# A change to a kernel

A Trainium2 kernel in raw Bass. Each change is traced through the code before it is run; then its result is given, and at the end why.

## The inputs

From the reference program:

~~~python
kernel_name = 'mk_xattn_ffn_d1_seqx_r4_22b2cf'
~~~

The reference program's inputs, by name, type and shape:

~~~text
x: float32 [16, 256, 256]
ctx_1024: float32 [16, 120, 256]
L0_xattn_Wq: float32 [256, 256]
L0_xattn_bq: float32 [256]
L0_xattn_Wk: float32 [256, 256]
L0_xattn_bk: float32 [256]
L0_xattn_Wv: float32 [256, 256]
L0_xattn_bv: float32 [256]
L0_ffn_Wr: float32 [8, 256]
L0_ffn_br: float32 [8]
L0_ffn_W1: float32 [8, 1024, 256]
L0_ffn_b1: float32 [8, 1024]
L0_ffn_W2: float32 [8, 256, 1024]
L0_ffn_b2: float32 [8, 256]
L0_ffn_ln_w: float32 [256]
L0_ffn_ln_b: float32 [256]
~~~

## The kernel

This version passes the check below. Parts that the changes do not touch are left out, as marked.

~~~python
from contextlib import ExitStack
import concourse.bass as bass
from concourse import mybir
F32 = mybir.dt.float32
F16 = mybir.dt.float16
BF16 = mybir.dt.bfloat16
I32 = mybir.dt.int32
U32 = mybir.dt.uint32
ALU = mybir.AluOpType
ACT = mybir.ActivationFunctionType
AX = mybir.AxisListType
P = 128
EPS_LN = 1e-5
EPS_FFN = 1e-12
W_SCALE = 64.0
def at_least(eng, sem, n):
    if not (isinstance(n, int) and n <= 0):
        eng.wait_ge(sem, n)
def alone(eng, sem, n, tally):
    if not (isinstance(n, int) and n <= 0):
        eng.wait_ge(sem, n)
        eng.sem_inc(tally, 1)
def build(nc, x, ctx_in, Wq, bq, Wk, bk, Wv, bv, Wr, br, W1, b1, W2, b2, ln_w, ln_b, out):
    NB, SQ, D = x.shape
    SK = ctx_in.shape[1]
    E, FF, _ = W1.shape
    KD = D // P
    KF = FF // P
    TJ = SQ // P
    NT = NB * TJ
    TOK = NB * SQ
    TOPK = 2
    TB = 2
    BT = TB * P
    BLOCKS = TOPK * TOK // BT + E - 1
    PER_EXPERT = TOK // BT
    TABLE = E * PER_EXPERT + E
    UNITS = TABLE * TB
    SCALE = float(D) ** -0.5
    assert KD == 2 and TJ == 2 and NB == 2 * E and BLOCKS % 2 == 1 and SK <= P
    slot_table = nc.dram_tensor("slot_table", (UNITS * P, 2), I32).ap()
    tokens_dram = nc.dram_tensor("tokens_dram", (TOK, D), F32).ap()
    expert_rows = nc.dram_tensor("expert_rows", (TOPK * TOK + UNITS * P, D), F32).ap()
# ... lines 44 to 52 left out
    with ExitStack() as stack:
        def sb(name, shape, dt=F32):
            return stack.enter_context(nc.sbuf_tensor(name, shape, dt))
        def sem(name):
            return stack.enter_context(nc.semaphore(name))
        def sem2(name):
            return [sem(f"{name}{i}") for i in range(2)]
        WE = KF * D
        w1hi = sb("w1hi", [P, E * WE], F16)
# ... lines 62 to 67 left out
        before = sb("before", [P, P], BF16)
# ... lines 69 to 71 left out
        minus_half = sb("minus_half", [P, 2, TJ])
        ids = sb("ids", [P, NT * TOPK, 2], I32)
        mt = sb("mt", [P, KD, D])
        wv_ext = sb("wv_ext", [P, KD, D + 1])
# ... lines 76 to 80 left out
        b1t = sb("b1t", [P, E * KF])
        stage = [sb(f"stage{i}", [P, KF * D]) for i in range(2)]
        late_lo = w2lo[:, (E - 2) * WE:].bitcast(F32)
        late_hi = w2hi[:, (E - 2) * WE:].bitcast(F32)
# ... lines 85 to 90 left out
        PADS = -(-UNITS // P)
        pad_rows = [late_hi[:, 1024 + 2 * P * i:1024 + 2 * P * (i + 1)].bitcast(I32).rearrange("p (q c) -> p q c", c=2)
                    for i in range(PADS)]
        ctx_sb = [sb(f"ctx_sb{i}", [P, D]) for i in range(2)]
# ... lines 95 to 102 left out
        xnt = sb("xnt", [P, KD, SQ])
        work = sb("work", [P, KD * SQ + 2 * KD * SK + 2 * D + 2 * SK + TJ * SK + TJ * P])
        cut = [0]
        def piece(rows, cols):
            cut[0] += cols
            return work[0:rows, cut[0] - cols:cut[0]]
        xn2t = piece(P, KD * SQ).rearrange("p (k q) -> p k q", k=KD)
        ctxt = piece(P, KD * SK).rearrange("p (k s) -> p k s", k=KD)
# ... lines 111 to 113 left out
        top = sb("top", [P, TJ])
        neg = sb("neg", [P, TJ])
        probs = piece(P, TJ * SK).rearrange("p (j s) -> p j s", j=TJ)
        psum_p = sb("psum_p", [P, TJ])
        rinv = sb("rinv", [P, TJ])
        pt = piece(SK, TJ * P).rearrange("p (j q) -> p j q", j=TJ)
        lg = sb("lg", [P, TJ, E])
        mx = sb("mx", [P, TJ, E])
        ix = sb("ix", [P, TJ, E], U32)
        ixf = sb("ixf", [P, TJ, TOPK])
        oh = sb("oh", [P, TJ, TOPK, E])
        chosen = sb("chosen", [P, TJ, E], BF16)
        seen = sb("seen", [P, E], BF16)
        slot_e = sb("slot_e", [P, TJ, E])
        prod = sb("prod", [P, TJ, TOPK, E])
        slotf = sb("slotf", [P, TJ * TOPK])
        slots = [sb(f"slots{i}", [P, TJ * TOPK], I32) for i in range(2)]
        rows_now = [sb(f"rows_now{i}", [P, TJ * TOPK, 2], I32) for i in range(2)]
        vals = sb("vals", [P, NB, TJ, TOPK])
        gate = sb("gate", [P, NB, TJ, TOPK])
        gexp = stage[0][:, 900:900 + NT]
        gsum = stage[0][:, 950:950 + NT]
        jota = sb("jota", [P, BLOCKS])
        passed = stage[0][:, 0:BLOCKS * E].rearrange("p (t e) -> p t e", e=E)
        skipped = stage[0][:, 1024:1024 + BLOCKS * E].rearrange("p (t e) -> p t e", e=E)
        endb = [stage[0][:, 320 + E * i:320 + E * (i + 1)] for i in range(4)]
        cnt, nblk_i = (stage[0][:, 400 + E * i:400 + E * (i + 1)].bitcast(I32) for i in range(2))
        nblk = stage[0][:, 400 + 2 * E:400 + 3 * E]
        eidf = stage[0][:, 600:600 + BLOCKS]
        firstf = stage[0][:, 700:700 + BLOCKS]
        rowf = stage[0][:, 800:800 + BLOCKS]
        eid = sb("eid", [P, BLOCKS], I32)
        woff = sb("woff", [1, BLOCKS], I32)
        row = sb("row", [1, BLOCKS], I32)
        idx_all = work[:, E * D:E * D + 2 * TB * BLOCKS].bitcast(I32).rearrange("p (t j c) -> p t j c", j=TB, c=2)
        gidx = [sb(f"gidx{i}", [P, TB], I32) for i in range(2)]
        sidx = [sb(f"sidx{i}", [P, TB], I32) for i in range(2)]
        b1s = [sb(f"b1s{i}", [P, KF]) for i in range(2)]
        b2_bc = work[:, 0:E * D]
        lnw_bc, lnb_bc = ctx_sb[0], ctx_sb[1]
        lnb_parts = ctx_sb[1][0:3, 0:D // 2].bitcast(BF16)
        lnb_split = [stage[1][0:3, D * i:D * i + D // 2].bitcast(BF16) for i in range(3)]
        lnb_rest = [stage[1][0:3, D * i:D * (i + 1)] for i in range(3, 7)]
        xg, y_sb = xn, xn2
        xparts = xnt[:, :, :].rearrange("p k q -> p (k q)").bitcast(F16).rearrange("p (i k q) -> p i k q", i=2, k=KD)
        xhi, xlo = xparts[:, 0, :, :], xparts[:, 1, :, :]
        h32 = stage[0][:, :]
        hhi = stage[1][:, 0:KF * P].bitcast(F16)
        hlo = stage[1][:, KF * P:2 * KF * P].bitcast(F16)
        def by_batch(t):
            return t[:, :].bitcast(F32).rearrange("p (b j d) -> p b j d", b=NB, j=TJ)
        first, second = by_batch(w1hi), by_batch(w2lo)
        w1lo_f = w1lo[:, :].bitcast(F32).rearrange("p (n d) -> p n d", d=D)
# ... lines 167 to 174 left out
        bank = [stack.enter_context(nc.psum_tensor(f"bank{i}", [P, 512], F32)) for i in range(8)]
# ... lines 176 to 189 left out
        HB = len(f_h)
# ... lines 191 to 260 left out
        out_mm = sem("out_mm")
        stats3 = sem("stats3")
        rn3_ready = sem("rn3_ready")
        zn_ready = sem("zn_ready")
        zw_ready = sem("zw_ready")
        o_ready = sem("o_ready")
        stored = sem2("stored")
        norm_self = sem("norm_self")
        tally_dve = sem("tally_dve")
        tally_pool = sem("tally_pool")
        stats_self = sem("stats_self")
        max_self = sem("max_self")
        top_self = sem("top_self")
        slot_self = sem("slot_self")
        z_self = sem("z_self")
        block = stack.enter_context(nc.Block())
        N_SMALL = 6
        PEEL = 8
        GROUPS = 3
        LATE = 4
        ROUTED = 64
        def group_of(t, project, i):
            if project is not None and i < GROUPS:
                m, p = project
                return GROUPS * (2 * m + p) + i, (i + p) % 2, p, p, m, i
            if isinstance(t, int) and NB < t <= NB + LATE:
                r = t - NB - 1
                return GROUPS * NB + 4 * r + i, i % 2, r % 2, r // 2, 4 * (r % 2) + i, GROUPS
            return None
        def steps(eng, step, last):
            def one(m, u):
                back = []
                for d in range(6):
                    t = 2 * m + u
                    inside = not isinstance(t, int) or 0 <= t - d < NB
                    back.append((m - (d + 1 - u) // 2, (u + d) % 2) if inside else None)
                step(2 * m + u, u, *back)
            for t in range(PEEL):
                one(t // 2, t % 2)
            with eng.Fori(PEEL // 2, NB // 2) as m:
                one(m, 0)
                one(m, 1)
            for t in range(NB, NB + last):
                one(t // 2, t % 2)
        @block.sync
        def _(sp):
            def load_rows_in(m, p):
                b = 2 * m + p
                at_least(sp, x_loaded[p], 16 * m)
                sp.dma_start(x1[:, bass.ds(b, 1), :, :].rearrange("p a j d -> p (a j) d"), x_v[:, bass.ds(b, 1), :, :].rearrange("p a j d -> p (a j) d")).then_inc(x_loaded[p], 16)
                at_least(sp, ctxt_mm, b - 1)
                sp.dma_start(ctx_sb[p][0:SK, :], ctx_v[:, bass.ds(b, 1), :].rearrange("p a d -> p (a d)")).then_inc(ctx_loaded[p], 16)
            def load_weights(m, p):
                b = 2 * m + p
                at_least(sp, w_mm, GROUPS * (b - 1))
                if p:
                    dst = stage[1][:, :].rearrange("p (k f) -> p k f", k=KD)[:, :, 0:GROUPS * 2 * P]
                    src = w2_v[:, bass.ds(m, 1), :, 0:GROUPS * 2 * P]
                else:
                    dst = stage[0][:, 0:GROUPS * 2 * D].rearrange("p (c d) -> p c d", d=D)
                    src = w1_v[:, bass.ds(m, 1), 0:GROUPS * 2, :]
                sp.dma_start(dst, src.rearrange("p a c d -> p (a c) d")).then_inc(w_loaded[p], 16)
            def load_late(r):
                sp.wait_ge(w_mm, GROUPS * (NB - 1) if r == 0 else GROUPS * NB + 4 * (r - 1))
                e = slice(4 * (r % 2), 4 * (r % 2) + 4)
                if r < 2:
                    dst = stage[r % 2][:, :].rearrange("p (e c d) -> p e c d", e=4, d=D)
                    src = w1_v[:, e, GROUPS * 2:, :]
                else:
                    dst = stage[r % 2][:, :].rearrange("p (e k f) -> p e k f", e=4, k=KD)
                    src = w2_v[:, e, :, GROUPS * 2 * P:]
                for a in range(4):
                    ins = sp.dma_start(dst[:, a], src[:, a]).then_inc(w_loaded[r % 2], 16)
            for w, src in enumerate((Wq, Wk, Wv)):
                sp.dma_start(wqkv[:, w, :, :], src.rearrange("(k p) d -> p k d", p=P)).then_inc(proj_w_loaded, 16)
            with nc.allow_non_contiguous_dma(reason="two short bias columns"):
                sp.dma_start(bqk[:, 0, :], bq.rearrange("(k p) -> p k", p=P)).then_inc(small_loaded, 16)
                sp.dma_start(bqk[:, 1, :], bk.rearrange("(k p) -> p k", p=P)).then_inc(small_loaded, 16)
            sp.dma_start(wr_in, Wr).then_inc(small_loaded, 16)
            sp.dma_start(b1_in, b1.rearrange("e (c p) -> (e c) p", p=P)).then_inc(small_loaded, 16)
            sp.dma_start(bv_bc[:, :], bv.partition_broadcast(P)).then_inc(small_loaded, 16)
            sp.dma_start(br_bc[:, :], br.partition_broadcast(P)).then_inc(small_loaded, 16)
            load_rows_in(0, 0)
            load_weights(0, 0)
            load_rows_in(0, 1)
            sp.wait_ge(consts_pool, 1)
            for i in range(PADS):
                n = min(P, UNITS - i * P)
                sp.dma_start(table_v[i * P:i * P + n, :], pad_rows[i][0:n].rearrange("p q c -> p (q c)")).then_inc(table_blank, 16)
            load_weights(0, 1)
            def step(t, u, measure, project, attend, renorm, route, publish):
                ahead = measure is not None and not (isinstance(t, int) and t < 2)
                if ahead:
                    load_rows_in(*measure)
                if isinstance(t, int) and NB <= t < NB + LATE:
                    load_late(t - NB)
                if route is not None:
                    mr, pr = route
                    r = 2 * mr + pr
                    sp.wait_ge(xn2_ready, r + 1)
                    sp.dma_start(tok_v[:, bass.ds(r, 1), :, :].rearrange("p a j d -> p (a j) d"), xn2[pr][:, :, :]).then_inc(xn2_stored[pr], 16)
                if ahead:
                    load_weights(*measure)
            steps(sp, step, 4)
            sp.wait_ge(ctxt_mm, NB)
            sp.dma_start(lnb_bc[:, :], ln_b.partition_broadcast(P)).then_inc(shift_loaded, 16)
            for p in range(2):
                sp.wait_ge(published[p], ROUTED * NB // 2)
            sp.wait_ge(blocks_ready, 1)
            def load_rows(m, p):
                j = 2 * m + p
                at_least(sp, idx_loaded[p], 16 * m)
                r = sp.value_load(row[0:1, bass.ds(j, 1)], min_val=0, max_val=TABLE - 1)
                sp.dma_start(idx_all[:, bass.ds(j, 1), :, :].rearrange("p a j c -> p (a j c)"),
                             slot_table[bass.ds(r * BT, BT), :].rearrange("(p j) c -> p (j c)", j=TB)).then_inc(idx_loaded[p], 16)
            for p in range(2):
                load_rows(0, p)
            sp.dma_start(b2_bc, b2.rearrange("e d -> (e d)").partition_broadcast(P)).then_inc(late_loaded, 16)
            sp.dma_start(lnw_bc[:, :], ln_w.partition_broadcast(P)).then_inc(late_loaded, 16)
            with sp.Fori(1, BLOCKS // 2) as m:
                load_rows(m, 0)
                load_rows(m, 1)
            load_rows(BLOCKS // 2, 0)
            sp.wait_ge(y_mm, HB * BLOCKS)
            sp.wait_ge(scattered[0], 16 * TB * (BLOCKS // 2 + 1))
            sp.wait_ge(scattered[1], 16 * TB * (BLOCKS // 2))
            def load_pair(m, p):
                at_least(sp, rows_loaded[p], 32 * m)
                for dst, src in ((first, first_v), (second, second_v)):
                    sp.dma_start(dst[:, bass.ds(2 * m + p, 1), :, :].rearrange("p a j d -> p (a j) d"),
                                 src[:, bass.ds(2 * m + p, 1), :, :].rearrange("p a j d -> p (a j) d")).then_inc(rows_loaded[p], 16)
# ... lines 392 to 400 left out
        def _(pool):
# ... lines 402 to 417 left out
            nc.gpsimd.iota(slot0[:, :], [[TOK, E]], base=0, channel_multiplier=0, allow_small_or_imprecise_dtypes=True)
            nc.gpsimd.iota(jota[:, :], [[1, BLOCKS]], base=0, channel_multiplier=0, allow_small_or_imprecise_dtypes=True)
            nc.gpsimd.iota(ids[:, :, 0], [[P, NT], [0, TOPK]], base=0, channel_multiplier=1)
            nc.gpsimd.iota(ids[:, :, 1], [[P, NT], [TOK, TOPK]], base=0, channel_multiplier=1).then_inc(consts_pool, 1)
            tick = [1]
            def then_self(ins):
                tick[0] += 1
                ins.then_inc(pool_self, 1)
                pool.wait_ge(pool_self, tick[0])
            def norm(count, mean, var, nmu, ve, half, scale, shift, eps, ready):
                nc.gpsimd.tensor_scalar(nmu, mean, -1.0, None, ALU.mult)
                nc.gpsimd.tensor_scalar(ve, var, eps, None, ALU.add).then_inc(norm_self, 1)
                pool.wait_ge(norm_self, 2 * count + 1)
                nc.gpsimd.tensor_tensor(scale, ve, half, ALU.pow).then_inc(norm_self, 1)
                pool.wait_ge(norm_self, 2 * count + 2)
                nc.gpsimd.tensor_tensor(shift, nmu, scale, ALU.mult).then_inc(ready, 1)
            def step(t, u, measure, project, attend, renorm, route, publish):
                if measure is not None or renorm is not None:
                    w = slice(0 if measure is not None else 1, 2 if renorm is not None else 1)
                    at_least(pool, xn_ready, min(t - 1, NB) if isinstance(t, int) else t - 1)
                    at_least(pool, xn2_ready, t - 4)
                    alone(pool, stats_ready, t + 1, tally_pool)
# ... lines 440 to 446 left out
                if publish is not None:
                    m, p = publish
                    b = 2 * m + p
                    n = TJ * TOPK
                    if isinstance(b, int) and b == 0:
                        pool.wait_ge(table_blank, 16 * PADS)
                    at_least(pool, published[p], ROUTED * m)
# ... lines 454 to 475 left out
            def give(m, p):
                j = 2 * m + p
                at_least(pool, scattered[p], 16 * TB * m)
                nc.gpsimd.tensor_copy(sidx[p][:, :], idx_all[:, bass.ds(j, 1), :, 1].rearrange("p a j -> p (a j)")).then_inc(sidx_ready, 1)
                pool.wait_ge(sidx_ready, j + 1)
                alone(pool, y_ready, j + 1, tally_pool)
                for t in range(TB):
                    nc.gpsimd.indirect_dma_start(
                        out=expert_rows, out_offset=bass.IndirectOffsetOnAxis(ap=sidx[p][:, t:t + 1], axis=0),
                        in_=y_sb[p][:, t, :], in_offset=None).then_inc(scattered[p], 16)
# ... lines 486 to 494 left out
            give(0, 1)
            with pool.Fori(1, BLOCKS // 2 - 1) as m:
                fetch(m + 1, 1)
                give(m, 0)
                fetch(m + 2, 0)
                give(m, 1)
            m = BLOCKS // 2 - 1
            give(m, 0)
            give(m, 1)
            give(m + 1, 0)
            def finish(m, p):
                b = 2 * m + p
                at_least(pool, zn_ready, b - 1)
                alone(pool, rn3_ready, b, tally_pool)
                alone(pool, stats3, b + 1, tally_pool)
                norm(NB + 3 + b, mv3[p][:, :, 0], mv3[p][:, :, 1], nmu[0][:, 0, :], ve[0][:, 0, :], minus_half[:, 0, :],
                     rn3[p][:, 0, :], rn3[p][:, 1, :], EPS_FFN, rn3_ready)
            def affine(m, p):
                b = 2 * m + p
                pool.wait_ge(zn_ready, b + 1)
                at_least(pool, o_ready, b - 1)
                nc.gpsimd.tensor_tensor(zw_sb[p], zn_sb[p], lnw_bc[:, :].unsqueeze(1).to_broadcast([P, TJ, D]),
                                        ALU.mult).then_inc(zw_ready, 1)
# ... lines 518 to 531 left out
        def _(pe):
# ... lines 533 to 545 left out
            for c in range(KD):
                nc.tensor.transpose(bank[4][:, c * E:(c + 1) * E], wr_in[:, c * P:(c + 1) * P], ident[0:E, 0:E])
            nc.tensor.transpose(bank[4][:, 64:64 + E * KF], b1_in, ident[0:E * KF, 0:E * KF]).then_inc(setup_mm, 1)
            pe.wait_ge(bq_spread, 1)
            for c in range(KD):
                for k in range(KD):
                    nc.tensor.matmul(bank[5][:, c:c + 1], wk[:, k, c * P:(c + 1) * P], bqk[:, 0, k:k + 1],
                                     start=(k == 0), stop=(k == KD - 1))
            for c in range(KD):
                for k in range(KD):
                    nc.tensor.matmul(bank[5][:, 2 + c:3 + c], wq[:, k, c * P:(c + 1) * P], bqk[:, 1, k:k + 1],
                                     start=(k == 0), stop=(k == KD - 1))
            for k in range(KD):
                ins = nc.tensor.matmul(bank[5][:, 4:5], bq_rep[:, k, :], bqk[:, 1, k:k + 1],
                                       start=(k == 0), stop=(k == KD - 1))
            ins.then_inc(setup_mm, 2)
            pe.wait_ge(setup_ev, 5)
            def transpose_group(t, project, i):
                if group_of(t, project, i) is None:
                    return
                n, w, p, second_w, e, g = group_of(t, project, i)
                if i == 0:
                    pe.wait_ge(w_loaded[p], 16 * (e + 1) if project is not None else 16 * (E + 4 * (second_w + 1)))
                at_least(pe, wlo_ready, n - 1)
                for q in range(4):
                    c, k = q // 2, q % 2
                    if project is not None:
                        c += 2 * g
                        col = k * FF + c * P if second_w else c * D + k * P
                    else:
                        col = i * 4 * P + (k * 2 * P + c * P if second_w else c * D + k * P)
                    ins = nc.tensor.transpose(b_w[w][:, q * P:(q + 1) * P], stage[p][:, col:col + P], ident[:, :])
                ins.then_inc(w_mm, 1)
            def turned(out, src, count):
                for k in range(KD):
                    for j in range(TJ):
                        ins = nc.tensor.transpose(out[:, k, j * P:(j + 1) * P], src[:, j, k * P:(k + 1) * P], ident[:, :])
                ins.then_inc(count, 1)
            def step(t, u, measure, project, attend, renorm, route, publish):
                if attend is not None:
                    ma, pa = attend
                    a = 2 * ma + pa
                    pe.wait_ge(xnt_ready, a + 1)
                    pe.wait_ge(kt_ready, a + 1)
                    pe.wait_ge(v_ready, a + 1)
                    at_least(pe, pt_ready, a)
                    for j in range(TJ):
                        for k in range(KD):
                            nc.tensor.matmul(b_s[:, j, :], xnt[:, k, j * P:(j + 1) * P], kt[:, k, :],
                                             start=(k == 0), stop=False)
                        ins = nc.tensor.matmul(b_s[:, j, :], ones[0:SK, :], s_diag[pa], start=False, stop=True)
# ... lines 597 to 606 left out
                if route is not None:
                    mr, pr = route
                    r = 2 * mr + pr
                    pe.wait_ge(xn2_ready, r + 1)
                    pe.wait_ge(xnt_ready, min(t - 1, NB) if isinstance(t, int) else t - 1)
                    turned(b_x, xn2[pr], x2t_mm)
                if publish is not None:
# ... lines 614 to 644 left out
                if route is not None:
                    pe.wait_ge(xn2t_ready, r + 1)
                    at_least(pe, slot_self, 5 * r - 4)
                    for j in range(TJ):
                        for k in range(KD):
                            ins = nc.tensor.matmul(b_lg[:, j, :], xn2t[:, k, j * P:(j + 1) * P], wrt[:, k, :],
                                                   start=(k == 0), stop=(k == KD - 1))
                    ins.then_inc(lg_mm, 1)
                if attend is not None:
                    pe.wait_ge(pt_ready, a + 1)
                    at_least(pe, x1_ready, a)
                    for j in range(TJ):
                        ins = nc.tensor.matmul(b_o[:, j, :], pt[:, j, :], v_sb[pa], start=True, stop=True)
                    ins.then_inc(o_mm, 1)
                transpose_group(t, project, 2)
                transpose_group(t, project, 3)
            steps(pe, step, 5)
            pe.wait_ge(seen_ready, NB)
            pe.wait_ge(slots_ready, NB)
            nc.tensor.matmul(bank[5][:, 0:E], ones_bf[:, :], seen[:, :], start=True, stop=True).then_inc(count_mm, 1)
            pe.wait_ge(xn2t_ready, NB)
            pe.wait_ge(wlo_ready, GROUPS * NB + 4 * LATE)
            pe.wait_ge(blocks_ready, 1)
            def turn(m, p):
                j = 2 * m + p
                pe.wait_ge(gathered[p], 16 * TB * (m + 1))
                at_least(pe, xlo_ready, j)
                for k in range(KD):
                    for t in range(TB):
                        ins = nc.tensor.transpose(f_x[:, k, t * P:(t + 1) * P], xg[p][:, t, k * P:(k + 1) * P], ident[:, :])
                ins.then_inc(xg_mm, 1)
            def weights_at(m, p):
                return pe.value_load(woff[0:1, bass.ds(2 * m + p, 1)], min_val=0, max_val=(E - 1) * WE)
            def up(m, p, at, after):
                j = 2 * m + p
                pe.wait_ge(xlo_ready, j + 1)
                for c in range(KF):
                    q = c // 2
                    dst = f_h[q][:, (c % 2) * BT:(c % 2 + 1) * BT]
                    if c % 2 == 0:
                        at_least(pe, gelu_ready, HB * (j - 1) + q + 1)
                    if c == KF - 3:
                        later = weights_at(*after)
                    for k in range(KD):
                        col = bass.ds(at + (c * D + k * P), P)
                        nc.tensor.matmul(dst, w1hi[:, col], xhi[:, k, :], start=(k == 0), stop=False)
                        nc.tensor.matmul(dst, w1hi[:, col], xlo[:, k, :], start=False, stop=False)
                        ins = nc.tensor.matmul(dst, w1lo[:, col], xhi[:, k, :], start=False, stop=(k == KD - 1))
                    if c % 2 == 1:
                        ins.then_inc(h_mm, 1)
                return later
            def down(m, p, at, after=None, turned=None):
                j = 2 * m + p
                later = None
                at_least(pe, y_ready, j)
                for c in range(KF):
                    if c == KF // 2 and turned is not None:
                        turn(*turned)
                    if c % 2 == 0:
                        pe.wait_ge(split_ready, HB * j + c // 2 + 1)
                    if c == KF - 3 and after is not None:
                        later = weights_at(*after)
                    col = bass.ds(at + c * D, D)
                    for t in range(TB):
                        h = slice(c * BT + t * P, c * BT + (t + 1) * P)
                        nc.tensor.matmul(f_y[t], hhi[:, h], w2hi[:, col], start=(c == 0), stop=False)
                        nc.tensor.matmul(f_y[t], hhi[:, h], w2lo[:, col], start=False, stop=False)
                        ins = nc.tensor.matmul(f_y[t], hlo[:, h], w2hi[:, col], start=False, stop=(c == KF - 1))
                    if c % 2 == 1:
                        ins.then_inc(y_mm, 1)
                return later
            def pair(m):
                at = up(m, 1, weights_at(m, 1), (m, 0))
                at = down(m, 0, at, (m + 1, 0), turned=(m + 1, 0))
                at = up(m + 1, 0, at, (m, 1))
                down(m, 1, at, turned=(m + 1, 1))
            LAST = BLOCKS // 2 - 1
# ... lines 722 to 731 left out
            down(LAST + 1, 0, weights_at(LAST + 1, 0))
            pe.wait_ge(gelu_ready, HB * BLOCKS)
            pe.wait_ge(shift_split, 1)
            def sum_up(m, p):
                b = 2 * m + p
                at_least(pe, o_ready, b - 1)
                for j in range(TJ):
                    nc.tensor.matmul(b_out[p][:, j, :], ident[:, :], x1[:, bass.ds(b, 1), j, :].rearrange("p a d -> p (a d)"),
                                     start=True, stop=False)
                    ins = nc.tensor.matmul(b_out[p][:, j, :], ones_bf[0:3, :], lnb_parts, start=False, stop=True)
                ins.then_inc(out_mm, 1)
# ... lines 743 to 748 left out
        def _(act):
            act.wait_ge(setup_mm, 2)
            for c in range(KD):
                nc.scalar.copy(mt[:, c, :], bank[c][:, 0:D])
                ins = nc.scalar.copy(wv_ext[:, c, 0:D], bank[2 + c][:, 0:D])
            ins.then_inc(setup_ev, 1)
            act.wait_ge(setup_mm, 3)
            nc.scalar.copy(wrt[:, :, :], bank[4][:, 0:KD * E].rearrange("p (k e) -> p k e", k=KD))
            nc.scalar.copy(b1t[:, :], bank[4][:, 64:64 + E * KF]).then_inc(setup_ev, 1)
            act.wait_ge(setup_mm, 5)
            nc.scalar.copy(wv_ext[:, :, D], bank[5][:, 0:2])
            nc.scalar.copy(g_col[:, :], bank[5][:, 2:4])
            nc.scalar.copy(c_col[:, :], bank[5][:, 4:5]).then_inc(setup_ev, 1)
            act.wait_ge(setup_ev, 3)
            nc.scalar.activation(ident_c[:, :], ident[:, :], ACT.Identity, scale=c_col[:, 0:1]).then_inc(setup_ev, 2)
            act.wait_ge(setup_ev, 5)
            act.wait_ge(table_blank, 16 * PADS)
            def high_part(t, project, i):
                if group_of(t, project, i) is None:
                    return
                n, w, p, second_w, e, g = group_of(t, project, i)
                act.wait_ge(w_mm, n + 1)
                dst = w2hi if second_w else w1hi
                nc.scalar.activation(dst[:, bass.ds(e * WE + g * 512, 512)], b_w[w], ACT.Copy,
                                     scale=W_SCALE).then_inc(whi_ready, 1)
            def normalised(out, batch, u, which, done):
                for j in range(TJ):
                    ins = nc.scalar.activation(out[:, j, :], x1[:, bass.ds(batch, 1), j, :].rearrange("p a d -> p (a d)"),
                                               ACT.Identity, bias=rn[u][:, which, 1, j:j + 1], scale=rn[u][:, which, 0, j:j + 1])
                ins.then_inc(done, 1)
            def step(t, u, measure, project, attend, renorm, route, publish):
                if project is not None:
                    m, p = project
                    b = 2 * m + p
                    act.wait_ge(ctxt_mm, b + 1)
                    nc.scalar.copy(ctxt[:, :, :], b_ctxt).then_inc(ctxt_ready, 1)
                if route is not None:
                    mr, pr = route
                    r = 2 * mr + pr
                    act.wait_ge(x2t_mm, r + 1)
                    at_least(act, lg_mm, r)
                    nc.scalar.copy(xn2t[:, :, :], b_x).then_inc(xn2t_ready, 1)
                if attend is not None:
# ... lines 792 to 797 left out
                    ins.then_inc(exp_ready, 1)
                high_part(t, project, 0)
                if project is not None:
                    act.wait_ge(xt_mm, b + 1)
# ... lines 802 to 806 left out
                    ins.then_inc(kt_ready, 1)
                if attend is not None:
                    act.wait_ge(pt_mm, a + 1)
                    nc.scalar.copy(pt[:, :, :], b_pt).then_inc(pt_ready, 1)
                high_part(t, project, 1)
                if measure is not None:
                    mn, pn = measure
                    act.wait_ge(rn_ready, t + 1)
                    at_least(act, xt_mm, t - 1)
                    normalised(xn[pn], 2 * mn + pn, u, 0, xn_ready)
                high_part(t, project, 2)
                if renorm is not None:
                    ms, ps = renorm
                    n = 2 * ms + ps
                    act.wait_ge(rn_ready, t + 1)
                    at_least(act, x2t_mm, n - 1)
                    at_least(act, xn2_stored[ps], 16 * ms)
                    normalised(xn2[ps], n, u, 1, xn2_ready)
                high_part(t, project, 3)
            steps(act, step, 5)
            act.wait_ge(gate_diff, 1)
            nc.scalar.activation(gexp, gexp, ACT.Exp).then_inc(gate_exp, 1)
            nc.scalar.activation(c_col[:, :], c_col[:, :], ACT.Gelu)
            def x_high(m, p):
                j = 2 * m + p
                act.wait_ge(xg_mm, j + 1)
                at_least(act, h_mm, HB * j)
                nc.scalar.copy(xhi, f_x).then_inc(xhi_ready, 1)
            def gelu(m, p, q):
                j = 2 * m + p
                act.wait_ge(h_mm, HB * j + q + 1)
                if q == 0:
                    act.wait_ge(b1_staged, j + 1)
                at_least(act, split_ready, HB * (j - 1) + q + 1)
                for c in (2 * q, 2 * q + 1):
                    ins = nc.scalar.activation(h32[:, c * BT:(c + 1) * BT], f_h[q][:, (c % 2) * BT:(c % 2 + 1) * BT],
                                               ACT.Gelu, bias=b1s[p][:, c:c + 1], scale=1.0 / W_SCALE)
                ins.then_inc(gelu_ready, 1)
            def ahead(m1, p1, m2, p2):
                for q in range(HB):
                    gelu(m1, p1, q)
                x_high(m2, p2)
            x_high(0, 0)
            ahead(0, 0, 0, 1)
            ahead(0, 1, 1, 0)
            ahead(1, 0, 1, 1)
            with act.Fori(1, BLOCKS // 2 - 1) as m:
                ahead(m, 1, m + 1, 0)
                ahead(m + 1, 0, m + 1, 1)
            m = BLOCKS // 2 - 1
            ahead(m, 1, m + 1, 0)
            for q in range(HB):
                gelu(m + 1, 0, q)
            act.wait_ge(h_mm, HB * BLOCKS)
            act.wait_ge(rn2_kept, NB)
            def again(m, p):
                b = 2 * m + p
                at_least(act, z_ready, b - 1)
                for j in range(TJ):
                    ins = nc.scalar.activation(xf_sb[p][:, j, :], x1[:, bass.ds(b, 1), j, :].rearrange("p a d -> p (a d)"), ACT.Identity,
                                               bias=rn2[:, bass.ds(b, 1), 1, j], scale=rn2[:, bass.ds(b, 1), 0, j])
                ins.then_inc(xf_ready, 1)
            def normal(m, p):
                b = 2 * m + p
                act.wait_ge(rn3_ready, b + 1)
                at_least(act, zw_ready, b - 1)
                for j in range(TJ):
                    ins = nc.scalar.activation(zn_sb[p][:, j, :], z_sb[p][:, j, :], ACT.Identity,
                                               bias=rn3[p][:, 1, j:j + 1], scale=rn3[p][:, 0, j:j + 1])
                ins.then_inc(zn_ready, 1)
            def store(m, p):
                b = 2 * m + p
                act.wait_ge(o_ready, b + 1)
                act.dma_start(out_v[:, bass.ds(b, 1), :, :].rearrange("p a j d -> p (a j) d"), o_sb[p]).then_inc(stored[p], 16)
# ... lines 881 to 891 left out
                    normal(m, p)
                    store(m - 1, p)
            m = NB // 2 - 1
            for p in range(2):
                normal(m, p)
                store(m - 1, p)
            for p in range(2):
                store(m, p)
        @block.vector
        def _(dve):
            tick = [0]
            def chain(ins):
                tick[0] += 1
                ins.then_inc(dve_self, 1)
                dve.wait_ge(dve_self, tick[0])
            dve.wait_ge(small_loaded, 16 * N_SMALL)
            nc.vector.tensor_copy(bq_rep, bqk[:, 0, :].unsqueeze(2).to_broadcast([P, KD, P])).then_inc(bq_spread, 1)
            def low_part(t, project, i):
                if group_of(t, project, i) is None:
                    return
                n, w, p, second_w, e, g = group_of(t, project, i)
                dve.wait_ge(whi_ready, n + 1)
                hi, lo = (w2hi, w2lo) if second_w else (w1hi, w1lo)
                col = bass.ds(e * WE + g * 512, 512)
                nc.vector.scalar_tensor_tensor(out=lo[:, col], in0=b_w[w], scalar=W_SCALE, in1=hi[:, col],
                                               op0=ALU.mult, op1=ALU.subtract).then_inc(wlo_ready, 1)
            def rows_of(batch, j):
                return x1[:, bass.ds(batch, 1), j, :].rearrange("p a d -> p (a d)")
            def step(t, u, measure, project, attend, renorm, route, publish):
                m, p = project or (0, 0)
                ma, pa = attend or (0, 0)
                mr, pr = route or (0, 0)
                mk, pk = publish or (0, 0)
                b, a, r, k = 2 * m + p, 2 * ma + pa, 2 * mr + pr, 2 * mk + pk
                if attend is not None:
                    dve.wait_ge(s_mm, a + 1)
                    nc.vector.tensor_reduce(top[:, :], b_s, AX.X, ALU.max).then_inc(max_self, 1)
                if attend is not None:
                    dve.wait_ge(max_self, 2 * a + 1)
                    nc.vector.tensor_scalar(neg[:, :], top[:, :], -SCALE, None, ALU.mult).then_inc(max_ready, 1)
                measured = [(w, 2 * z[0] + z[1]) for w, z in enumerate((measure, renorm)) if z is not None]
# ... lines 933 to 947 left out
                if publish is not None:
                    dve.wait_ge(slot_self, 5 * k + 2)
                    nc.vector.tensor_tensor(seen[:, :], seen[:, :], chosen[:, 1, :], ALU.add).then_inc(seen_ready, 1)
                    for j in range(TJ):
                        ins = nc.vector.tensor_tensor(prod[:, j, :, :], oh[:, j, :, :],
                                                      slot_e[:, j, :].unsqueeze(1).to_broadcast([P, TOPK, E]), ALU.mult)
                        ins.then_inc(slot_self, 1)
# ... lines 955 to 960 left out
                if publish is not None:
                    dve.wait_ge(slot_self, 5 * k + 4)
                    nc.vector.tensor_reduce(slotf[:, :], prod[:, :, :, :].rearrange("p j k e -> p (j k) e"), AX.X, ALU.add).then_inc(slot_self, 1)
                low_part(t, project, 0)
                if publish is not None:
                    at_least(dve, published[pk], ROUTED * mk)
                    dve.wait_ge(slot_self, 5 * k + 5)
                    nc.vector.tensor_copy(slots[pk][:, :], slotf[:, :]).then_inc(slots_ready, 1)
                if project is not None:
                    dve.wait_ge(v_mm, b + 1)
                    if isinstance(b, int) and b == 0:
                        dve.wait_ge(setup_ev, 5)
                    nc.vector.tensor_tensor(v_sb[p], b_v[:, 0:D], bv_bc[0:SK, :], ALU.add)
# ... lines 974 to 978 left out
                if route is not None:
                    dve.wait_ge(lg_mm, r + 1)
                    nc.vector.tensor_tensor(lg[:, :, :], b_lg, br_bc[:, :].unsqueeze(1).to_broadcast([P, TJ, E]), ALU.add).then_inc(top_self, 1)
                low_part(t, project, 1)
                if route is not None:
                    alone(dve, top_self, 5 * r + 1, tally_dve)
# ... lines 985 to 994 left out
                if route is not None:
# ... lines 996 to 1001 left out
                    nc.vector.tensor_copy(ixf[:, :, :], ix[:, :, 0:TOPK]).then_inc(top_self, 1)
                low_part(t, project, 2)
                if route is not None:
                    dve.wait_ge(top_self, 5 * r + 4)
                    nc.vector.tensor_tensor(oh[:, :, :, :].rearrange("p j k e -> p (j k) e"),
                                            iota8[:, :].unsqueeze(1).to_broadcast([P, TJ * TOPK, E]),
                                            ixf[:, :, :].rearrange("p j k -> p (j k)").unsqueeze(2).to_broadcast([P, TJ * TOPK, E]),
                                            ALU.is_equal).then_inc(top_self, 1)
                if route is not None:
                    dve.wait_ge(top_self, 5 * r + 5)
                    nc.vector.tensor_tensor(chosen[:, :, :], oh[:, :, 0, :], oh[:, :, 1, :], ALU.add).then_inc(chosen_ready, 1)
                low_part(t, project, 3)
            steps(dve, step, 5)
            dve.wait_ge(count_mm, 1)
            chain(nc.vector.tensor_scalar(cnt, bank[5][:, 0:E], float(BT - 1), None, ALU.add))
            chain(nc.vector.tensor_scalar(nblk_i, cnt, BT.bit_length() - 1, None, ALU.arith_shift_right))
            chain(nc.vector.tensor_copy(nblk, nblk_i))
            chain(nc.vector.tensor_copy(endb[0], nblk))
            for s, d in enumerate((1, 2, 4)):
                nc.vector.tensor_copy(endb[s + 1][:, 0:d], endb[s][:, 0:d])
                chain(nc.vector.tensor_tensor(endb[s + 1][:, d:E], endb[s][:, d:E], endb[s][:, 0:E - d], ALU.add))
            ends = endb[3].unsqueeze(1).to_broadcast([P, BLOCKS, E])
            chain(nc.vector.tensor_tensor(passed, ends, jota[:, :].unsqueeze(2).to_broadcast([P, BLOCKS, E]), ALU.is_le))
            nc.vector.tensor_reduce(eidf, passed[:, :, 0:E - 1], AX.X, ALU.add)
            chain(nc.vector.tensor_tensor(skipped[:, :, 0:E - 1], passed[:, :, 0:E - 1],
                                          nblk[:, 0:E - 1].unsqueeze(1).to_broadcast([P, BLOCKS, E - 1]), ALU.mult))
            nc.vector.tensor_copy(eid[:, :], eidf)
            nc.vector.tensor_scalar(woff[:, :], eidf[0:1, :], float(WE), None, ALU.mult)
            chain(nc.vector.tensor_reduce(firstf, skipped[:, :, 0:E - 1], AX.X, ALU.add))
            chain(nc.vector.scalar_tensor_tensor(out=rowf, in0=eidf, scalar=float(PER_EXPERT), in1=jota[:, :],
                                                 op0=ALU.mult, op1=ALU.add))
            chain(nc.vector.tensor_tensor(firstf, rowf, firstf, ALU.subtract))
            nc.vector.tensor_copy(row[:, :], firstf[0:1, :]).then_inc(blocks_ready, 1)
            v2 = vals[:, :, :, :].rearrange("p b j k -> p (b j) k")
            g2 = gate[:, :, :, :].rearrange("p b j k -> p (b j) k")
            nc.vector.tensor_tensor(gexp, v2[:, :, 1], v2[:, :, 0], ALU.subtract).then_inc(gate_diff, 1)
            dve.wait_ge(gate_exp, 1)
            chain(nc.vector.tensor_scalar(gsum, gexp, 1.0, None, ALU.add))
            chain(nc.vector.reciprocal(g2[:, :, 0], gsum))
            nc.vector.tensor_tensor(g2[:, :, 1], gexp, g2[:, :, 0], ALU.mult)
            dve.wait_ge(shift_loaded, 16)
            left = lnb_bc[0:3, :]
            for i in range(3):
                chain(nc.vector.tensor_copy(lnb_split[i], left))
                if i < 2:
                    chain(nc.vector.tensor_tensor(lnb_rest[i], left, lnb_split[i], ALU.subtract))
                    left = lnb_rest[i]
            chain(nc.vector.tensor_scalar(lnb_rest[2], lnb_split[0], ident[0:3, 0:1], None, ALU.mult))
            chain(nc.vector.scalar_tensor_tensor(out=lnb_rest[3], in0=lnb_split[1], scalar=ident[0:3, 1:2], in1=lnb_rest[2],
                                                 op0=ALU.mult, op1=ALU.add))
            nc.vector.scalar_tensor_tensor(out=lnb_parts, in0=lnb_split[2], scalar=ident[0:3, 2:3], in1=lnb_rest[3],
                                           op0=ALU.mult, op1=ALU.add).then_inc(shift_split, 1)
            def x_low(m, p):
                j = 2 * m + p
                dve.wait_ge(xhi_ready, j + 1)
                nc.vector.tensor_tensor(xlo, f_x, xhi, ALU.subtract).then_inc(xlo_ready, 1)
            def split(m, p, parts=range(HB)):
                j = 2 * m + p
                for q in parts:
                    s = slice(q * 2 * BT, (q + 1) * 2 * BT)
                    dve.wait_ge(gelu_ready, HB * j + q + 1)
                    at_least(dve, y_mm, HB * (j - 1) + q + 1)
                    nc.vector.tensor_copy(hhi[:, s], h32[:, s]).then_inc(hhi_ready, 1)
                    dve.wait_ge(hhi_ready, HB * j + q + 1)
                    nc.vector.tensor_tensor(hlo[:, s], h32[:, s], hhi[:, s], ALU.subtract).then_inc(split_ready, 1)
            def y_out(m, p):
                j = 2 * m + p
                e = dve.value_load(eid[0:1, bass.ds(j, 1)], min_val=0, max_val=E - 1)
                dve.wait_ge(y_mm, HB * (j + 1))
                at_least(dve, scattered[p], 16 * TB * m)
                for t in range(TB):
                    ins = nc.vector.scalar_tensor_tensor(out=y_sb[p][:, t, :], in0=f_y[t], scalar=1.0 / W_SCALE,
                                                         in1=b2_bc[:, bass.ds(e * D, D)], op0=ALU.mult, op1=ALU.add)
                ins.then_inc(y_ready, 1)
            def ahead(m1, p1, m2, p2):
                split(m1, p1, range(HB // 2))
                x_low(m2, p2)
                split(m1, p1, range(HB // 2, HB))
# ... lines 1080 to 1086 left out
            y_out(0, 1)
            with dve.Fori(1, BLOCKS // 2 - 1) as m:
                ahead(m, 1, m + 1, 0)
                y_out(m, 0)
                ahead(m + 1, 0, m + 1, 1)
                y_out(m, 1)
            m = BLOCKS // 2 - 1
            ahead(m, 1, m + 1, 0)
            y_out(m, 0)
# ... lines 1096 to 1116 left out
            def measure_z(m, p):
                alone(dve, z_ready, 2 * m + p + 1, tally_dve)
                for j in range(TJ):
                    ins = nc.vector.bn_aggr(mv3[p][:, j, :], st3[p][:, j, :])
                ins.then_inc(stats3, 1)
            def finish(m, p):
                b = 2 * m + p
                dve.wait_ge(zw_ready, b + 1)
                dve.wait_ge(out_mm, b + 1)
                at_least(dve, stored[p], 16 * m)
                nc.vector.tensor_tensor(o_sb[p], b_out[p], zw_sb[p], ALU.add).then_inc(o_ready, 1)
# ... lines 1128 to 1140 left out
_INS = ['x', 'ctx_1024', 'L0_xattn_Wq', 'L0_xattn_bq', 'L0_xattn_Wk', 'L0_xattn_bk', 'L0_xattn_Wv', 'L0_xattn_bv',
        'L0_ffn_Wr', 'L0_ffn_br', 'L0_ffn_W1', 'L0_ffn_b1', 'L0_ffn_W2', 'L0_ffn_b2', 'L0_ffn_ln_w', 'L0_ffn_ln_b']
_OUTS = [((16, 256, 256), 'float32')]
def kernel(**inputs):
# ... lines 1145 to 1150 left out
    for name in _INS:
        a = _np.ascontiguousarray(inputs[name])
        arrays[f"in_{name}_dram"] = a
        args.append(nc.dram_tensor(f"in_{name}_dram", a.shape, _mybir.dt.from_np(a.dtype), kind="ExternalInput").ap())
    for i, (shape, dtype) in enumerate(_OUTS):
        dt = _mybir.dt.from_np(_np.dtype(dtype))
        args.append(nc.dram_tensor(f"out_{i}_dram", shape, dt, kind="ExternalOutput").ap())
    build(nc, *args)
    r = _run(nc, [arrays], core_ids=[0])
    got = tuple(r.results[0][f"out_{i}_dram"] for i in range(len(_OUTS)))
    return got[0]
~~~

## The check

Each version is built for the chip and then run in the instruction-level simulator with its race detector on. The run must end, and the outputs must be finite and agree with the reference within bounds. A version can fail by a data race, a semaphore race, a deadlock, NaN or inf, wrong values, a read of memory that it has not written, or a refusal by the build. The simulator fills memory that was never written with NaN and refuses most reads of bytes that still belong to an earlier tile.

## Change 1, to the kernel above

~~~diff
--- before.py
+++ after.py
@@ -131,17 +131,17 @@
         rows_now = [sb(f"rows_now{i}", [P, TJ * TOPK, 2], I32) for i in range(2)]
         vals = sb("vals", [P, NB, TJ, TOPK])
         gate = sb("gate", [P, NB, TJ, TOPK])
-        gexp = stage[0][:, 900:900 + NT]
-        gsum = stage[0][:, 950:950 + NT]
+        gexp = prod[:, :, :, :].rearrange("p j k e -> p (j k e)")[:, 0:NT]
+        gsum = oh[:, :, :, :].rearrange("p j k e -> p (j k e)")[:, 0:NT]
         jota = sb("jota", [P, BLOCKS])
-        passed = stage[0][:, 0:BLOCKS * E].rearrange("p (t e) -> p t e", e=E)
-        skipped = stage[0][:, 1024:1024 + BLOCKS * E].rearrange("p (t e) -> p t e", e=E)
-        endb = [stage[0][:, 320 + E * i:320 + E * (i + 1)] for i in range(4)]
-        cnt, nblk_i = (stage[0][:, 400 + E * i:400 + E * (i + 1)].bitcast(I32) for i in range(2))
-        nblk = stage[0][:, 400 + 2 * E:400 + 3 * E]
-        eidf = stage[0][:, 600:600 + BLOCKS]
-        firstf = stage[0][:, 700:700 + BLOCKS]
-        rowf = stage[0][:, 800:800 + BLOCKS]
+        passed = work[:, 0:BLOCKS * E].rearrange("p (t e) -> p t e", e=E)
+        skipped = work[:, 1024:1024 + BLOCKS * E].rearrange("p (t e) -> p t e", e=E)
+        endb = [work[:, 320 + E * i:320 + E * (i + 1)] for i in range(4)]
+        cnt, nblk_i = (work[:, 400 + E * i:400 + E * (i + 1)].bitcast(I32) for i in range(2))
+        nblk = work[:, 400 + 2 * E:400 + 3 * E]
+        eidf = work[:, 600:600 + BLOCKS]
+        firstf = work[:, 700:700 + BLOCKS]
+        rowf = work[:, 800:800 + BLOCKS]
         eid = sb("eid", [P, BLOCKS], I32)
         woff = sb("woff", [1, BLOCKS], I32)
         row = sb("row", [1, BLOCKS], I32)
@@ -278,15 +278,25 @@
         PEEL = 8
         GROUPS = 3
         LATE = 4
+        SLOT = 2
         ROUTED = 64
         def group_of(t, project, i):
             if project is not None and i < GROUPS:
                 m, p = project
-                return GROUPS * (2 * m + p) + i, (i + p) % 2, p, p, m, i
-            if isinstance(t, int) and NB < t <= NB + LATE:
-                r = t - NB - 1
-                return GROUPS * NB + 4 * r + i, i % 2, r % 2, r // 2, 4 * (r % 2) + i, GROUPS
-            return None
+                return GROUPS * (2 * m + p) + i, (i + p) % 2, p, p, m, i, i == 0
+            if not isinstance(t, int) or t <= NB:
+                return None
+            if t > NB + 4:
+                r = t - NB - 4
+            elif i == SLOT:
+                r, i = 0, t - NB - 1
+            else:
+                return None
+            return GROUPS * NB + 4 * r + i, i % 2, r % 2, r // 2, 4 * (r % 2) + i, GROUPS, i == 0
+        def late_groups(do):
+            for r in range(1, LATE):
+                for i in range(4):
+                    do(NB + 4 + r, None, i)
         def steps(eng, step, last):
             def one(m, u):
                 back = []
@@ -352,7 +362,7 @@
                 ahead = measure is not None and not (isinstance(t, int) and t < 2)
                 if ahead:
                     load_rows_in(*measure)
-                if isinstance(t, int) and NB <= t < NB + LATE:
+                if isinstance(t, int) and NB <= t < NB + 2:
                     load_late(t - NB)
                 if route is not None:
                     mr, pr = route
@@ -362,6 +372,8 @@
                 if ahead:
                     load_weights(*measure)
             steps(sp, step, 4)
+            for r in range(2, LATE):
+                load_late(r)
             sp.wait_ge(ctxt_mm, NB)
             sp.dma_start(lnb_bc[:, :], ln_b.partition_broadcast(P)).then_inc(shift_loaded, 16)
             for p in range(2):
@@ -563,8 +575,8 @@
             def transpose_group(t, project, i):
                 if group_of(t, project, i) is None:
                     return
-                n, w, p, second_w, e, g = group_of(t, project, i)
-                if i == 0:
+                n, w, p, second_w, e, g, starts = group_of(t, project, i)
+                if starts:
                     pe.wait_ge(w_loaded[p], 16 * (e + 1) if project is not None else 16 * (E + 4 * (second_w + 1)))
                 at_least(pe, wlo_ready, n - 1)
                 for q in range(4):
@@ -573,7 +585,7 @@
                         c += 2 * g
                         col = k * FF + c * P if second_w else c * D + k * P
                     else:
-                        col = i * 4 * P + (k * 2 * P + c * P if second_w else c * D + k * P)
+                        col = (e % 4) * 4 * P + (k * 2 * P + c * P if second_w else c * D + k * P)
                     ins = nc.tensor.transpose(b_w[w][:, q * P:(q + 1) * P], stage[p][:, col:col + P], ident[:, :])
                 ins.then_inc(w_mm, 1)
             def turned(out, src, count):
@@ -662,6 +674,7 @@
             pe.wait_ge(seen_ready, NB)
             pe.wait_ge(slots_ready, NB)
             nc.tensor.matmul(bank[5][:, 0:E], ones_bf[:, :], seen[:, :], start=True, stop=True).then_inc(count_mm, 1)
+            late_groups(transpose_group)
             pe.wait_ge(xn2t_ready, NB)
             pe.wait_ge(wlo_ready, GROUPS * NB + 4 * LATE)
             pe.wait_ge(blocks_ready, 1)
@@ -766,7 +779,7 @@
             def high_part(t, project, i):
                 if group_of(t, project, i) is None:
                     return
-                n, w, p, second_w, e, g = group_of(t, project, i)
+                n, w, p, second_w, e, g, starts = group_of(t, project, i)
                 act.wait_ge(w_mm, n + 1)
                 dst = w2hi if second_w else w1hi
                 nc.scalar.activation(dst[:, bass.ds(e * WE + g * 512, 512)], b_w[w], ACT.Copy,
@@ -824,9 +837,16 @@
                     normalised(xn2[ps], n, u, 1, xn2_ready)
                 high_part(t, project, 3)
             steps(act, step, 5)
+            for i in range(2):
+                high_part(NB + 5, None, i)
             act.wait_ge(gate_diff, 1)
             nc.scalar.activation(gexp, gexp, ACT.Exp).then_inc(gate_exp, 1)
             nc.scalar.activation(c_col[:, :], c_col[:, :], ACT.Gelu)
+            for i in range(2, 4):
+                high_part(NB + 5, None, i)
+            for r in range(2, LATE):
+                for i in range(4):
+                    high_part(NB + 4 + r, None, i)
             def x_high(m, p):
                 j = 2 * m + p
                 act.wait_ge(xg_mm, j + 1)
@@ -909,7 +929,7 @@
             def low_part(t, project, i):
                 if group_of(t, project, i) is None:
                     return
-                n, w, p, second_w, e, g = group_of(t, project, i)
+                n, w, p, second_w, e, g, starts = group_of(t, project, i)
                 dve.wait_ge(whi_ready, n + 1)
                 hi, lo = (w2hi, w2lo) if second_w else (w1hi, w1lo)
                 col = bass.ds(e * WE + g * 512, 512)
@@ -1039,6 +1059,7 @@
             chain(nc.vector.tensor_scalar(gsum, gexp, 1.0, None, ALU.add))
             chain(nc.vector.reciprocal(g2[:, :, 0], gsum))
             nc.vector.tensor_tensor(g2[:, :, 1], gexp, g2[:, :, 0], ALU.mult)
+            late_groups(low_part)
             dve.wait_ge(shift_loaded, 16)
             left = lnb_bc[0:3, :]
             for i in range(3):
~~~

### Trace

1. Hunks in order.
 - Aliases: `gexp` moves to `prod` and `gsum` to `oh`. `passed`, `skipped`, `endb`, `cnt`, `nblk_i`, `nblk`, `eidf`, `firstf`, `rowf` move from `stage[0]` to `work` at the same columns.
 - `group_of`: late groups are remapped and gain a seventh value; `SLOT` and `late_groups` are new.
 - SP: `load_late(0)` and `load_late(1)` stay in steps; 2 and 3 follow them.
 - PE: the `starts` test, `col` by `e % 4`, and `late_groups(transpose_group)` after `count_mm`.
 - ACT: high parts for t=21..23 sit around the gate exponential.
 - DVE: `late_groups(low_part)` comes after the gates, before `shift_loaded`.

2. Shapes. NB=16, E=8, D=256, TJ=2, NT=32, BLOCKS=39. The late group is g=3, so KF=8 and WE=2048. `prod` and `oh` are [128,2,2,8] F32, 32 flat columns, so `[:, 0:NT]` fits exactly. In `work`, `passed` takes 0:312, `endb` 320:352, `cnt`/`nblk_i`/`nblk` 400:424, `eidf` 600:639, `firstf` 700:739, `rowf` 800:839, `skipped` 1024:1336. They are mutually disjoint. `idx_all` already reaches 2204, so all are in bounds.

3. Does a late reader of `work` race with the DVE block table? `xn2t` is 0:512 and `ctxt` starts at 512 (512:768 for SK=128). The pieces after it are left out (111 to 113), but the printed code feeds `kt`, `s_diag` and `v_sb` to PE. DVE begins with `dve.wait_ge(count_mm, 1)`. That matmul is behind every step matmul on PE, and the Trainium skill states that matmuls start and complete in program order. ACT's writes of `xn2t`, `ctxt`, `kt` and `pt` were awaited by those matmuls, so they precede too. `probs` and `pt` come last in `work`, after the 2D and 2SK columns of the omitted pieces, beyond column 1336. Closed.

4. Does the `b2_bc` DMA into `work[:, 0:2048]` destroy table values? SP issues it after `sp.wait_ge(blocks_ready, 1)`, incremented by the copy `row <- firstf`. The copies to `eid` and `woff` precede chained instructions that were awaited. After `blocks_ready` DVE's gate lines use only `gexp`, `gsum`, `gate` and `vals`; this is where a `gexp` left in `work` would have been hit, but it is in `prod`. Closed.

5. Are `prod` and `oh` free? The last read of `prod` is the `slotf` reduce, awaited by `slot_self, 5 * k + 5`. `oh` is read for `prod` (awaited at 5k+4) and for `chosen`, whose increment feeds the PE work preceding `count_mm`. ACT's in-place Exp waits for `gate_diff`; DVE waits for `gate_exp` before reading. `gsum` is chained before the reciprocal. No printed Pool or PE instruction reads either buffer.

6. `group_of` by hand. t=16: project b=15, n=45,46,47, with w=1,0,1; i=3 gives None because t<=NB. t=17, i=2: r=0, i becomes 0, n=48, w=0, e=0, `starts` true. t=18,19,20: n=49,50,51. t=21: r=1, n=52..55, p=1, e=4..7. t=22: r=2, n=56..59, p=0, second_w=1, e=0..3. t=23: n=60..63. Every group occurs once, in order. Inside Fori t is not int, project exists, and i=3 returns None. With e=4*(r%2)+i, `e % 4` restores the local index; `col` steps 512, matching the `(e c d)` and `(e k f)` staging.

7. PSUM reuse of `b_w`. n=48 uses w=0, last used by n=46; the wait `wlo_ready >= 47` covers group 46. n=49 waits for 48, covering group 47. n=52 waits for 51, covering group 50. n=63 waits for 62, covering 61. The alternation never breaks. Could `bank[5]` for `count_mm` be a `b_w` bank, now that transposes follow it while DVE reads `cnt`? Bank names are in 176 to 189, left out. In the passing order, the count matmul waited only for `slots_ready`, incremented before low parts 1 to 3 at t=20, which read both `b_w` banks. Aliasing would have raced there, so it is a separate bank.

8. Staging. `load_late(0)` waits for `w_mm >= 45`: stage[0]'s b=14 groups 42..44 are turned. `load_late(1)` waits for 48. `load_late(2)` waits for 52, so n=48..51 have left stage[0]; `load_late(3)` waits for 56, so n=52..55 have left stage[1]. `w_loaded[0]` expects 16*(8+4)=192, then 256; each full count includes four DMAs, and the later four are issued only after the earlier ones were consumed. No wait is met by a mixture. The table no longer lies in stage[0], so load 2 cannot overwrite it.

9. Deadlock at t=17..20? PE's slot 2 is at the step's end; before it PE needs `pt_ready`, which ACT gives before its high part 2, and data that DVE gives before its low part 2. ACT's high part 2 needs n+1 transposes and DVE's needs `whi_ready`. The placement is that of project group 2. SP leaves its steps without needing later groups.

10. Deadlock after steps? PE issues `count_mm`, then n=52 (wlo 51) and n=53 (wlo 52), both satisfied by low parts 50 and 51 in steps. It stops at n=54 for wlo 53. ACT does high 52 and 53, then waits for `gate_diff`, which DVE reaches with only `count_mm`. ACT does Exp; DVE resumes and does low 52 on `whi_ready >= 53`. PE goes to n=54, 55, giving w_mm 56; SP loads r=3. SP waits for neither `blocks_ready` nor `published` before that load. DVE reaches 64 before needing `shift_loaded`, which SP issues after load 3. No cycle.

11. Does anything consume weights too early? PE still has `pe.wait_ge(wlo_ready, GROUPS * NB + 4 * LATE)` = 64, and low implies high. f_x, f_h, f_y matmuls follow it. `lnb_split`/`lnb_rest` in stage[1] are written on DVE after low 63, which required w_mm 64, so all stage[1] reads ended. `h32` in stage[0] is written after `h_mm`, behind the same transposes.

12. Neighbours. High parts after the Gelu warm-up use Copy; the Trainium skill says copy is in every table set. The unpackings of PE, ACT and DVE all take seven values. The ACT and DVE order of groups 52..63 matches PE's.

13. Weighing: no fault was met. The riskiest new access is the block table in `work`, closed in front by `dve.wait_ge(count_mm, 1)` and behind by `sp.wait_ge(blocks_ready, 1)`. Residual risk is in omitted Pool lines and aliases. The forecast is a pass.

Verdict before the run: it passes the check (chance of passing: 90 in 100).

### Result

The version passed the check.

## Why change 1 passed

A near version deadlocked:

~~~text
DeadlockException: Deadlock detected!
simulate(): machine quiescent with 46 timeline(s) still parked — deadlock:
  core 0 I-2152: parked on SemWait { wait: SyncWait { sync_type: semaphore, id: 152, ant_name: Some("wlo_ready"), wait_mode: sem_ge_imm, wait_value: Some(53), wait_reg: None }, receive_overhead_ns: 29 }
  core 0 I-222: parked on SemWait { wait: SyncWait { sync_type: semaphore, id: 150, ant_name: Some("w_mm"), wait_mode: sem_ge_imm, wait_value: Some(56), wait_reg: None }, receive_overhead_ns: 0 }
[cut]
~~~

From that version to this one:

~~~diff
--- before.py
+++ after.py
@@ -838,9 +838,11 @@
                 high_part(t, project, 3)
             steps(act, step, 5)
-            for i in range(4):
+            for i in range(2):
                 high_part(NB + 5, None, i)
             act.wait_ge(gate_diff, 1)
             nc.scalar.activation(gexp, gexp, ACT.Exp).then_inc(gate_exp, 1)
             nc.scalar.activation(c_col[:, :], c_col[:, :], ACT.Gelu)
+            for i in range(2, 4):
+                high_part(NB + 5, None, i)
             for r in range(2, LATE):
                 for i in range(4):
~~~

The change moves late groups 52 to 63 behind the count matmul, so PE, ACT and DVE must interleave them with the gate exponential.

The tight point is group 54. PE waits there for `at_least(pe, wlo_ready, n - 1)`, that is 53, which only DVE's low part of group 52 supplies. DVE runs `late_groups(low_part)` after `dve.wait_ge(gate_exp, 1)`, and ACT gives `gate_exp` with its Exp.

In the passing version ACT does only `for i in range(2)` first. High parts 52 and 53 need `w_mm` 53 and 54, which PE reaches with `wlo_ready` at 52. ACT then runs Exp, DVE resumes, low part 52 raises `wlo_ready` to 53, and PE continues.

The near version had `for i in range(4)` before Exp. ACT's high part 54 needs `w_mm` 55, which group 54 alone gives. The cycle is PE on DVE, DVE on ACT, ACT on PE. The message prints a wait on `wlo_ready` for 53, the value PE needs at group 54, and one on `w_mm` for 56, the value of `load_late(3)`: 48 + 4 * 2. The latter is likely a consequence, since `w_mm` stops at 54. The ACT and DVE waits are cut from the message.

The deciding rule comes from the code: each engine's stream runs in order past its waits. A chip run was not run.

The trace in hindsight. The forecast was right. Step 10 decided it: it stops PE at 54 for `wlo_ready` 53 and lets ACT do Exp after 52 and 53, exactly the point where the near version parked.

Step 7 is false in "the count matmul waited only for `slots_ready`": PE waits for `seen_ready` at NB as well, and in that order its transpose of group 63 had already waited for `wlo_ready` 62, so of the low parts only 2 and 3 at t=20 were left unordered with the count matmul. Its bank conclusion rests on left-out names and on the passing order. Step 3 takes SK as 128, where the inputs give 120, and leaves the pieces after `ctxt` unseen. Step 5 rests partly on left-out Pool lines. The pass settles these doubts for the simulator only.

To carry over. When work that alternates two PSUM banks among three engines is moved around another handshake, count how many groups the producer can issue before the consumer's first release, and put no more than that ahead of the handshake.
